# A change to a kernel

A Trainium2 kernel in raw Bass for eight cores. Each change is traced through the code before it is run; then its result is given, and at the end why.

## The inputs

The reference program's inputs, by name, type and shape, before any split over the cores:

~~~text
L0_attn_x: float32 [4, 4096, 2048]
L0_attn_wq_a: float32 [2048, 1536]
L0_attn_q_a_ln_w: float32 [1536]
L0_attn_wq_b: float32 [1536, 3072]
L0_attn_wkv_a: float32 [2048, 576]
L0_attn_kv_a_ln_w: float32 [512]
L0_attn_wkv_b: float32 [512, 4096]
L0_attn_wo: float32 [2048, 2048]
L0_ffn_W_router: float32 [2048, 8]
L0_ffn_We_gate: float32 [8, 2048, 1408]
L0_ffn_We_up: float32 [8, 2048, 1408]
L0_ffn_We_down: float32 [8, 1408, 2048]
L0_ffn_Ws_gate: float32 [2048, 2816]
L0_ffn_Ws_up: float32 [2048, 2816]
L0_ffn_Ws_down: float32 [2816, 2048]
~~~

## The kernel

This version passes the check below. Parts that the changes do not touch are left out, as marked.

~~~python
import numpy as np
from contextlib import ExitStack
import concourse.bass as bass
import concourse.mybir as mybir
from concourse.bass_utils import run_bass_kernel_spmd
F32 = mybir.dt.float32
BF16 = mybir.dt.bfloat16
I32 = mybir.dt.int32
AF = mybir.ActivationFunctionType
ALU = mybir.AluOpType
AX = mybir.AxisListType
B, S, H = 4, 4096, 2048
NH = 16
# ... lines 14 to 23 left out
E = 8
DE = 1408
DSH = 2816
TQ = 2048
NGA = S // 256
# ... lines 29 to 51 left out
wkva xa0 xa1 ropek wqa0 wqa1 wqa2 a_var a_std a_rs a_ln a_tr a_tv a_mm a_csq a_ks a_kst a_cn a_kc a_kp
a_qm a_qsq a_qs a_qst a_qn
qrope dmask wqn0 wqn1 wqp0 wqp1 wkvb0 wkvb1 c_skp c_one c_sc c_ex c_mk c_av c_pm c_pj c_qr c_sk c_kg c_gb c_gm
c_sq c_qg c_nr c_row c_on c_ot c_ov ost_0 ost_1
o_ld0 o_ld1 xd0 xd1 x2_st0 x2_st1 wo d_mm d_var d_std d_rs d_a d_x d_var2 d_std2 d_rs2 d_ln d_tr d_tv
ltm0 ltm1 wrt pre0 pre1 zx rcon e_rt e_sub e_ex e_oh e_rk e_sl e_ix tm0 tm1 tm2 tm3 sc0 sc1 sc2 sc3
# ... lines 58 to 68 left out
def units_to(h, st):
    pe_at = QP_AT if h < NH - 2 else ()
# ... lines 71 to 73 left out
def rope_before(h):
    return min(4 + 2 * h, 2 * NH)
# ... lines 76 to 79 left out
def build_program():
# ... lines 81 to 83 left out
    xb = din("xb", [S, H])
    wqa = din("wqa", [128, 12 * 2048])
    wqn = din("wqn", [QL, NH * DN])
    wqp = din("wqp", [QL, NH * DR])
    wkva = din("wkva", [128, 16 * 576])
    wkvb = din("wkvb", [KVL, NH * (DN + DV)])
    wo = din("wo", [128, NH * H])
    wrt = din("wrt", [H, E])
# ... lines 92 to 94 left out
    wsdp = din("wsdp", [128, NSF * H])
    zeros_in = din("zeros_in", [256, H // 2])
# ... lines 97 to 103 left out
    cosq_in = din("cosq", [128, TQ])
    sinqx_in = din("sinqx", [128, TQ])
    dmask_in = din("dmask", [2, 128, 128])
    gsel_in = din("gsel", [128, 512])
    out = nc.dram_tensor("out", [TQ, H], F32, kind="ExternalOutput").ap()
    o_scr = nc.dram_tensor("o_scr", [NH, DV, TQ], BF16, kind="Internal").ap()
    x2_scr = nc.dram_tensor("x2_scr", [TQ // 128, 128, H], F32, kind="Internal").ap()
    ln2tm_scr = nc.dram_tensor("ln2tm_scr", [TQ // 128, 128, H], BF16, kind="Internal").ap()
    xs_f = nc.dram_tensor("x_sorted", [NSLOT, H // 2], F32, kind="Internal").ap()
    x_sorted = xs_f.bitcast(BF16)
    y_scr = nc.dram_tensor("y_scr", [NSLOT, H], F32, kind="Internal").ap()
    wgu_scr = nc.dram_tensor("wgu_scr", [NF * E * 128, 4096], BF16, kind="Internal").ap()
    wd_scr = nc.dram_tensor("wd_scr", [4 * E * 128, NF * 512], BF16, kind="Internal").ap()
    wsgu_scr = nc.dram_tensor("wsgu_scr", [NSF, 128, 4096], BF16, kind="Internal").ap()
    wsd_scr = nc.dram_tensor("wsd_scr", [128, NSF * H], BF16, kind="Internal").ap()
    hs_scr = nc.dram_tensor("hs_scr", [8, 128, NSF, 256], BF16, kind="Internal").ap()
    wqn_r = wqn.rearrange("(qc p) m -> p qc m", p=128)
    wqp_r = wqp.rearrange("(qc p) m -> p qc m", p=128)
    wkvb_r = wkvb.rearrange("(cc p) m -> p cc m", p=128)
    o_r = o_scr.rearrange("h p q -> p h q")
    hs_w = hs_scr.rearrange("t p f n -> p f t n")
    with ExitStack() as es:
        s = {n: es.enter_context(nc.semaphore(n)) for n in SEMS}
        pst = [es.enter_context(nc.psum_tensor(f"ps{i}", [128, 512], F32)) for i in range(8)]
        ps = [t.ap() for t in pst]
# ... lines 129 to 134 stand in the diff
        gamq = sb(es, "gamq_sb", [QL // 128], F32)
        gamkv = sb(es, "gamkv_sb", [KVL // 128], F32)
        att = ExitStack()
        c_norm = sb(att, "c_norm", [KVL // 128, S], BF16, side="right")
# ... lines 139 to 148 stand in the diff
            kr_c = sb(sc, "kr_c", [256], F32, DR)
            kr_s = sb(sc, "kr_s", [256], F32, DR)
            sq_c = sb(sc, "sq_c", [4, 256], BF16)
            sq12 = sb(sc, "sq12", [12, 128], BF16)
            std_k = sb(sc, "std_k", [256], F32)
            std_q = sb(sc, "std_q", [128], F32)
            st6_a = sb(sc, "st6_a", [2, 4, 6], F32)
            mv_a = sb(sc, "mv_a", [2, 2], F32)
            vt_a = sb(sc, "vt_a", [2], F32)
            rstd_a = sb(sc, "rstd_a", [2], F32)
# ... lines 159 to 168 stand in the diff
            q_pe = sb(sc, "q_pe", [2, 2, TQ], BF16, DR + 1)
# ... lines 170 to 178 stand in the diff
            grow = sb(sc, "grow", [512], BF16)
            gblk = sb(sc, "gblk", [8], F32)
            gkp = sb(sc, "gkp", [1], F32)
            gmax = sb(sc, "gmax", [1], F32)
            shift = sb(sc, "shift", [1], F32)
            rs = sb(sc, "rs", [2], F32)
            o_n = sb(sc, "o_n", [4, 128], BF16)
# ... lines 186 to 191 stand in the diff
        c_b = rcon[:, 136:320].rearrange("p (b e) -> p b e", e=E)
        c_fo = rcon[:, 320:331]
        c_no = rcon[:, 331:335]
        c_k = rcon[:, 335:463].rearrange("p (e k) -> p e k", k=16)
        gate1 = sb(es, "gate1", [16], F32)
        gate2 = sb(es, "gate2", [16], F32)
        slot_i = sb(es, "slot_i", [2, 16], I32)
        wgu_i = sb(es, "wgu_i", [NBK, NF], I32)
        wd_i = sb(es, "wd_i", [NBK, 4], I32)
        ln2T = sb(lnt, "ln2T", [16, TQ], BF16)
        with ExitStack() as sc:
            wo_sb = sb(sc, "wo_sb", [16, H], BF16, side="right")
            o_sb0 = sb(sc, "o_sb0", [16, 512], BF16, side="right")
            o_sb1 = sb(sc, "o_sb1", [16, 512], BF16)
            o_sb = (o_sb0, o_sb1)
            x_d = sb(sc, "x_d", [2, H], F32)
            x2_d = sb(sc, "x2_d", [2, H], F32)
            ln2_bf = sb(sc, "ln2_bf", [2, H], BF16)
            st6_d = sb(sc, "st6_d", [2, 4, 6], F32)
            mv_d = sb(sc, "mv_d", [2, 2], F32)
            rs_d = sb(sc, "rs_d", [2, 4], F32)
        ffn_a = ExitStack()
        wsgu_sb = sb(ffn_a, "wsgu_sb", [2, 2, 16, 128], BF16)
        h_st = sb(ffn_a, "h_st", [2, TQ], BF16)
        ffn_b = ExitStack()
        wgu_sb = sb(ffn_b, "wgu_sb", [3, 2, 16, 128], BF16)
        wd_sb = sb(ffn_b, "wd_sb", [3, NF, 512], BF16)
        x_tm = sb(ffn_b, "x_tm", [2, H], BF16)
        xT = sb(ffn_b, "xT", [2, 16, BS], BF16)
        h_e = sb(ffn_b, "h_e", [2, NF, BS], BF16)
        y_st = sb(ffn_b, "y_st", [4, 512], F32)
# ... lines 223 to 229 stand in the diff
            eqm = sb(sc, "eqm", [16, E], F32)
            cand = sb(sc, "cand", [16, E], F32)
            oh1 = sb(sc, "oh1", [16, E], F32)
            oh2 = sb(sc, "oh2", [16, E], F32)
            oh_bf = sb(sc, "oh_bf", [16, E], BF16)
            slotv = sb(sc, "slotv", [16, E], F32)
            r16 = sb(sc, "r16", [6, 16], F32)
            cnt = sb(sc, "cnt", [E], F32)
            kcmp = sb(sc, "kcmp", [E, 16], F32)
            nblk = sb(sc, "nblk", [E], F32)
            cume = sb(sc, "cume", [E], F32)
            sbase = sb(sc, "sbase", [E], F32)
            bcmp = sb(sc, "bcmp", [NBK, E], F32)
            eb = sb(sc, "eb", [NBK], F32)
            widx_f = sb(sc, "widx_f", [NBK, NF], F32)
            didx_f = sb(sc, "didx_f", [NBK, 4], F32)
        ffn_b.close()
        ffn_a.close()
        lnt.close()
        stg = xT.rearrange("p a c t -> p (a c t)").rearrange("p (s n) -> p s n", n=H)
        with ExitStack() as sc:
            wsd_sb = sb(sc, "wsd_sb", [NSF, H], BF16)
            hs_t = sb(sc, "hs_t", [2, NSF, 256], BF16)
            y1_t = sb(sc, "y1_t", [H], F32)
            y2_t = sb(sc, "y2_t", [H], F32)
            acc = sb(sc, "acc", [2, H], F32)
            x2_sb = sb(sc, "x2_sb", [2, H], F32)
# ... lines 257 to 261 left out
        def sync_program(sy):
# ... lines 263 to 265 left out
            for j in range(NGA):
                for t in range(2):
                    if j:
                        sy.wait_ge(s["a_ln"], 2 * (j - 1) + t + 1)
                    r0 = 256 * j + 128 * t
                    sy.dma_start(out=x_a[:, t, :], in_=xb[r0:r0 + 128, :]).then_inc(s[f"xa{t}"], 16)
                if j:
                    sy.wait_ge(s["a_kp"], j)
# ... lines 274 to 282 left out
            for h in range(NH + 1):
                for g in range(4):
                    n = 4 * (h - 1) + g
                    if n >= 0:
                        sy.wait_ge(s["c_ov"], n + 1)
                        sy.dma_start(out=o_scr[h - 1][:, 512 * g:512 * (g + 1)], in_=o_buf[:, n % 2, :]).then_inc(s[f"ost_{n % 2}"], 16)
                    if n == 4 * NH - 4:
                        sy.wait_ge(s["c_pj"], units_before(NH - 1))
                        sy.wait_ge(s["ost_0"], 32 * NH - 16)
                        load_heads(0)
            sy.wait_ge(s["ost_0"], 32 * NH)
            sy.wait_ge(s["ost_1"], 32 * NH)
            load_heads(1)
            sy.dma_start(out=rcon, in_=rcon_in).then_inc(s["rcon"], 16)
            for t in range(2):
                sy.dma_start(out=x_d[:, t, :], in_=xb[256 * t:256 * t + 128, :]).then_inc(s[f"xd{t}"], 16)
            for t in range(16):
                if t % 4 == 0 and 4 <= t < 12:
                    sy.wait_ge(s["d_mm"], 4 * t)
                    load_heads(t // 4 + 1)
                sy.wait_ge(s["d_x"], t + 1)
                sy.dma_start(out=x2_scr[t], in_=x2_d[:, t % 2, :]).then_inc(s[f"x2_st{t % 2}"], 16)
                if t + 2 < 16:
                    r0 = 256 * (t + 2)
                    sy.dma_start(out=x_d[:, t % 2, :], in_=xb[r0:r0 + 128, :]).then_inc(s[f"xd{t % 2}"], 16)
                sy.wait_ge(s["d_ln"], t + 1)
                sy.dma_start(out=ln2tm_scr[t], in_=ln2_bf[:, t % 2, :]).then_inc(s[f"ltm{t % 2}"], 16)
            for i in range(2):
# ... lines 311 to 318 stand in the diff
                    sy.wait_ge(s["s_mm"], 8 * (f - 1))
                sy.dma_start(out=wsgu_sb[:, b].rearrange("p a c m -> p (a c m)"), in_=wsgu_scr[f]).then_inc(s[f"ws{b}"], 16)
            def store_shared(f):
                sy.wait_ge(s["s_hm"], 4 * (f + 1))
                sy.dma_start(out=hs_w[:, f], in_=h_st[:, f % 2, :].rearrange("p (t n) -> p t n", n=256)).then_inc(s[f"hst{f % 2}"], 16)
            shared_weights(0)
            shared_weights(1)
            for t in range(16):
                if t >= 4:
                    sy.wait_ge(s[f"sc{t % 4}"], 32 * (t // 4))
                if t % 4 == 0 and 0 < t // 4 < SF0:
                    store_shared(t // 4 - 1)
                    shared_weights(t // 4 + 1)
                sy.dma_start(out=stg[:, t % 4, :], in_=ln2tm_scr[t]).then_inc(s[f"tm{t % 4}"], 16)
            for f in range(3, SF0):
                store_shared(f)
                if f + 2 <= min(SF0, NSF - 1):
                    shared_weights(f + 2)
            for i in range(4):
                sy.wait_ge(s[f"sc{i}"], 128)
            for b in range(NBK):
                if b == 0:
                    sy.dma_start(out=x_tm[:, 0, :], in_=x_sorted[0:128, :]).then_inc(s["x_ld"], 16)
# ... lines 342 to 369 left out
                sy.dma_start(out=hs_t[:, tp % 2], in_=hs_scr[tp]).then_inc(s[f"hs{tp % 2}"], 16)
            load_hidden(0)
            load_hidden(1)
            for t in range(16):
                if t >= 2:
                    sy.wait_ge(s[f"ost{t % 2}"], 16 * (t // 2))
                sy.dma_start(out=x2_sb[:, t % 2, :], in_=x2_scr[t]).then_inc(s[f"x2l{t % 2}"], 16)
                if t >= 1:
                    sy.wait_ge(s["f_out"], t)
                    sy.dma_start(out=out[128 * (t - 1):128 * t, :], in_=x2_sb[:, (t - 1) % 2, :]).then_inc(s[f"ost{(t - 1) % 2}"], 16)
                if t % 2 == 0 and 4 <= t + 2 < 16:
                    load_hidden(t // 2 + 1)
            sy.wait_ge(s["f_out"], 16)
            sy.dma_start(out=out[128 * 15:, :], in_=x2_sb[:, 1, :]).then_inc(s["ost1"], 16)
            sy.wait_ge(s["ost0"], 128)
            sy.wait_ge(s["ost1"], 128)
        def gpsimd_program(gp):
            gp.dma_start(out=id_bf, in_=id_in).then_inc(s["cst_g"], 16)
            gp.dma_start(out=ones_bf, in_=ones_in).then_inc(s["cst_g"], 16)
            for i in range(4):
                gp.dma_start(out=wkva_sb[:, 4 * i:4 * i + 4, :].rearrange("p a m -> p (a m)"),
                             in_=wkva[:, 2304 * i:2304 * (i + 1)]).then_inc(s["wkva"], 16)
# ... lines 392 to 401 stand in the diff
                elif i < 120:
                    r = slice(128 * (i - 88), 128 * (i - 87))
                    gp.dma_start(out=wd_scr[r, :], in_=wedp[r, :]).then_inc(s[pb], 16)
                elif i < 142:
                    gp.dma_start(out=wsgu_scr[i - 120], in_=wsgu[i - 120]).then_inc(s[pb], 16)
                else:
                    r = slice(4096 * (i - 142), 4096 * (i - 141))
                    gp.dma_start(out=wsd_scr[:, r], in_=wsdp[:, r]).then_inc(s[pb], 16)
            for j in range(12):
# ... lines 411 to 422 stand in the diff
                    gp.wait_ge(s["c_pj"], units_before(h - 2))
                gp.dma_start(out=wqn_sb[:, b], in_=wqn_r[:, :, 128 * h:128 * (h + 1)]).then_inc(s[f"wqn{b}"], 16)
                gp.dma_start(out=wkvb_sb[:, b], in_=wkvb_r[:, :, 256 * h:256 * (h + 1)]).then_inc(s[f"wkvb{b}"], 16)
                if h % 2 == 0 and h // 2 + 1 < NH // 2:
                    pair_weights(h // 2 + 1)
            def pair_weights(p):
                if p >= 2:
                    gp.wait_ge(s["c_pj"], units_before(2 * p - 4))
                gp.dma_start(out=wqp_sb[:, p % 2], in_=wqp_r[:, :, 128 * p:128 * (p + 1)]).then_inc(s[f"wqp{p % 2}"], 16)
# ... lines 432 to 437 stand in the diff
            gp.wait_ge(s["c_pj"], units_before(NH - 1))
# ... lines 439 to 453 stand in the diff
                for k in range(2):
                    gp.indirect_dma_start(out=x_sorted, out_offset=I_OFF(ap=slot_i[:, k, t:t + 1], axis=0),
                                          in_=stg[:, t % 4, :], in_offset=None).then_inc(s[f"sc{t % 4}"], 16)
            def gate_up(b, f):
                m = NF * b + f
                if m >= 3:
                    gp.wait_ge(s["r_mm"], 2 * (m - 2))
                gp.indirect_dma_start(out=wgu_sb[:, m % 3].rearrange("p a c m -> p (a c m)"), out_offset=None,
                                      in_=wgu_scr, in_offset=I_OFF(ap=wgu_i[:, b, f:f + 1], axis=0)).then_inc(s[f"wgu{m % 3}"], 16)
            def down(b, n):
                k = 4 * b + n
                if k >= 3:
                    gp.wait_ge(s["r_dn"], 2 * (k - 2))
                gp.indirect_dma_start(out=wd_sb[:, k % 3].rearrange("p a m -> p (a m)"), out_offset=None,
                                      in_=wd_scr, in_offset=I_OFF(ap=wd_i[:, b, n:n + 1], axis=0)).then_inc(s[f"wd{k % 3}"], 16)
            for b in range(NBK):
                for f in range(NF):
                    gate_up(b, f)
                    if f in (2, 5, 8):
                        down(b, f // 3)
                down(b, 3)
            gp.wait_ge(s["r_dn"], 8 * NBK)
# ... lines 476 to 486 left out
        def tensor_program(pe):
            def compress(j, first, last):
                fm = fm_a[:, j % 2]
                for m in range(first, last):
# ... lines 491 to 496 left out
                    for dc in range(16):
                        ins = pe.matmul(dst, wkva_sb[:, dc, 128 * m:min(128 * (m + 1), 576)], fm[:, dc, :],
                                        start=(dc == 0), stop=(dc == 15))
                    ins.then_inc(s["a_mm"], 1)
            def turn_tokens(j):
                pe.wait_ge(s["a_ln"], 2 * j + 2)
                for k in range(4):
# ... lines 504 to 506 left out
                    for c in range(4):
                        for t in range(2):
                            ins = pe.transpose(psb[6 + k % 2][:, 256 * c + 128 * t:256 * c + 128 * (t + 1)],
                                               ln_a[:, t, 128 * (4 * k + c):128 * (4 * k + c + 1)], id_bf)
                    ins.then_inc(s["a_tr"], 1)
# ... lines 512 to 525 left out
            def queries_a(j):
                for m in range(12):
                    if j == 0 and m % 4 == 0:
                        pe.wait_ge(s[f"wqa{m // 4}"], 64)
                    if j and m % 4 == 0:
                        pe.wait_ge(s["a_qn"], 12 * (j - 1) + m + 4)
                    for dc in range(16):
                        ins = pe.matmul(ps[3 + m // 4][:, 128 * (m % 4):128 * (m % 4 + 1)], wqa_sb[:, m, dc, :],
                                        fm_a[:, j % 2, dc, 0:128], start=(dc == 0), stop=(dc == 15))
# ... lines 535 to 539 left out
            for j in range(NGA):
# ... lines 541 to 545 left out
                if j + 1 < NGA:
# ... lines 547 to 549 left out
            sum_queries(NGA - 1)
# ... lines 551 to 558 left out
            def free_bank7():
# ... lines 560 to 563 left out
                if on7["ot"]:
                    pe.wait_ge(s["c_ov"], on7["ot"])
            def keys(h, kb):
# ... lines 567 to 569 left out
                for cc in range(4):
                    ins = pe.matmul(bank, wkvb_sb[:, h % 2, cc, 0:128], c_norm[:, cc, 512 * kb:512 * (kb + 1)],
                                    start=(cc == 0), stop=(cc == 3))
                ins.then_inc(s["c_pm"], 1)
            def values(h, grp):
                bank = free_unit()
                for kt in range(4):
                    ki = 4 * grp + kt
                    for cc in range(4):
                        ins = pe.matmul(bank[:, 128 * kt:128 * (kt + 1)], c_norm[:, cc, 128 * ki:128 * (ki + 1)],
                                        wkvb_sb[:, h % 2, cc, 128:256], start=(cc == 0), stop=(cc == 3))
                ins.then_inc(s["c_pm"], 1)
            def queries(h, qg):
# ... lines 583 to 585 left out
                for qc in range(12):
                    ins = pe.matmul(bank, wqn_sb[:, h % 2, qc, :], qn[:, qc, 512 * qg:512 * (qg + 1)],
                                    start=(qc == 0), stop=(qc == 11))
                ins.then_inc(s["c_pm"], 1)
            def rope_queries(p, qg):
# ... lines 591 to 593 left out
                for qc in range(12):
                    ins = pe.matmul(bank, wqp_sb[:, p % 2, qc, :], qn[:, qc, 512 * qg:512 * (qg + 1)],
# ... lines 596 to 602 left out
            def query_norms(h):
# ... lines 604 to 606 left out
                for i in range(4):
                    pe.matmul(ps[7], gsel[:, i, :], sq_q[:, i, :], start=(i == 0), stop=False)
                    ins = pe.matmul(ps[7], gsel[0:DR + 1, i, :], sq_p[:, i, :], start=False, stop=(i == 3))
# ... lines 610 to 643 left out
            pe.wait_ge(s["a_qn"], 12 * NGA)
            pe.wait_ge(s["a_cn"], NGA)
            pe.wait_ge(s["dmask"], 32)
# ... lines 647 to 657 left out
            for h in range(NH):
# ... lines 659 to 661 left out
                for st in range(STEPS):
# ... lines 663 to 670 left out
                    if h + 1 < NH:
# ... lines 672 to 678 left out
                        if st in QP_AT and pair_units(h)[0] < NH // 2:
# ... lines 680 to 684 left out
            attend(NH - 1, STEPS - 2)
            attend(NH - 1, STEPS - 1)
            turn_heads(4 * NH - 1)
            pe.wait_ge(s["c_ov"], 4 * NH)
# ... lines 689 to 717 left out
            pe.wait_ge(s["wrt"], 16)
            for t in range(16):
                for dc in range(16):
                    ins = pe.matmul(ps[0][:, E * t:E * (t + 1)], ln2T[:, dc, 128 * t:128 * (t + 1)], wrt_sb[:, dc, :],
                                    start=(dc == 0), stop=(dc == 15))
            ins.then_inc(s["e_rt"], 1)
            def shared_group(f, g):
# ... lines 725 to 730 left out
                for part in range(2):
                    bank = ps[2 * (n % 2) + part]
                    for dc in range(16):
                        ins = pe.matmul(bank, wsgu_sb[:, f % 2, part, dc, :], ln2T[:, dc, tc], start=(dc == 0), stop=(dc == 15))
# ... lines 735 to 763 left out
            for b in range(NBK):
                pe.wait_ge(s["r_tv"], 4 * (b + 1))
                for f in range(NF):
# ... lines 767 to 770 left out
                    for part in range(2):
                        for dc in range(16):
                            ins = pe.matmul(ps[4 + m % 2][:, BS * part:BS * (part + 1)], wgu_sb[:, m % 3, part, dc, :],
                                            xT[:, b % 2, dc, :], start=(dc == 0), stop=(dc == 15))
# ... lines 775 to 806 left out
        def vector_program(ve):
# ... lines 808 to 811 left out
            def token_stats(j):
                for t in range(2):
                    ve.wait_ge(s[f"xa{t}"], 16 * (j + 1))
                    for k in range(4):
                        ins = ve.bn_stats(st6_a[:, t, k, :], x_a[:, t, 512 * k:512 * (k + 1)])
                own(ins)
                if j:
                    ve.wait_ge(s["a_ln"], 2 * j)
# ... lines 820 to 827 left out
            def take_tokens(j):
                for k in range(4):
                    ve.wait_ge(s["a_tr"], 4 * j + k + 1)
                    ve.tensor_copy(fm_a[:, j % 2, 4 * k:4 * k + 4, :].rearrange("p a t -> p (a t)"),
                                   psb[6 + k % 2]).then_inc(s["a_tv"], 1)
            def norm_queries(j):
                ve.wait_ge(s["a_qst"], j + 1)
                own(ve.reciprocal(std_q, std_q))
                for m in range(12):
                    ve.scalar_tensor_tensor(qn[:, m, 128 * j:128 * (j + 1)], ps[3 + m // 4][:, 128 * (m % 4):128 * (m % 4 + 1)],
                                            gamq[:, m:m + 1], std_q, ALU.mult, ALU.mult).then_inc(s["a_qn"], 1)
            def rope_keys(j):
# ... lines 840 to 842 left out
                ve.tensor_mul(kr_s[0:32, :], ps[2][32:64, 0:256], sinkx[32:64, :])
                ve.tensor_mul(kr_s[32:64, :], ps[2][0:32, 0:256], sinkx[0:32, :]).then_inc(s["a_kc"], 1)
                ve.wait_ge(s["a_kc"], j + 1)
                ve.tensor_add(k_pe[0:DR, 256 * j:256 * (j + 1)], kr_c, kr_s).then_inc(s["a_kp"], 1)
            def norm_keys(j):
                ve.wait_ge(s["a_kst"], j + 1)
                own(ve.reciprocal(std_k, std_k))
                for m in range(4):
                    ins = ve.scalar_tensor_tensor(c_norm[:, m, 256 * j:256 * (j + 1)],
                                                  ps[m // 2][:, 256 * (m % 2):256 * (m % 2) + 256],
                                                  gamkv[:, m:m + 1], std_k, ALU.mult, ALU.mult)
                ins.then_inc(s["a_cn"], 1)
            ve.memset(eps_r, EPS_RMS).then_inc(s["c_one"], 1)
            ve.wait_ge(s["cst_s"], 48)
            ve.wait_ge(s["cst_g"], 32)
            token_stats(0)
            token_scale(0)
            token_stats(1)
            take_tokens(0)
            token_scale(1)
            for j in range(NGA):
                if j:
                    norm_queries(j - 1)
# ... lines 866 to 875 stand in the diff
            unit = Count()
            def next_unit():
                n = unit.n
                unit.up()
                ve.wait_ge(s["c_pm"], n + 1)
                return ps[5 + n % 2]
            def take_keys(h, kb):
                bank = next_unit()
                ve.tensor_copy(knope[:, h % 2, 512 * kb:512 * (kb + 1)], bank).then_inc(s["c_pj"], 1)
            def take_values(h, grp):
                bank = next_unit()
                ve.tensor_copy(v_ext[:, h % 2, 4 * grp:4 * (grp + 1), 0:128],
                               bank.rearrange("p (a b) -> p a b", b=128)).then_inc(s["c_pj"], 1)
            def take_queries(h, qg):
                bank = next_unit()
                ve.tensor_copy(qnope[:, h % 2, 512 * qg:512 * (qg + 1)], bank).then_inc(s["c_pj"], 1)
            def take_rope(p, qg):
                qc = slice(512 * qg, 512 * (qg + 1))
                bank = next_unit()
                ve.tensor_mul(rope_c, bank, cosq[:, qc])
                for r in (0, 32, 64, 96):
                    ins = ve.tensor_mul(rope_s[r:r + 32, :], bank[r ^ 32:(r ^ 32) + 32, :], sinqx[r ^ 32:(r ^ 32) + 32, qc])
                ins.then_inc(s["c_pj"], 1)
# ... lines 899 to 919 left out
            def mask(h, st):
                g, kt = place(st)
                n = STEPS * h + st
                if kt // 2 >= 4 * g:
                    ve.wait_ge(s["c_ex"], n + 1)
                    ve.tensor_mul(pT[:, n % NPT, 0:128], pT[:, n % NPT, 0:128], masks[:, kt % 2, :]).then_inc(s["c_mk"], 1)
# ... lines 926 to 936 left out
            def take_heads(n):
# ... lines 938 to 940 left out
                ve.tensor_copy(o_buf[:, n % 2, :], psb[7][:, 0:512]).then_inc(s["c_ov"], 1)
# ... lines 942 to 946 left out
            ve.wait_ge(s["qrope"], 32)
            ve.wait_ge(s["dmask"], 32)
# ... lines 949 to 958 left out
            for h in range(NH):
                for st in range(STEPS):
# ... lines 961 to 968 left out
                    if h + 1 < NH:
# ... lines 970 to 975 left out
                        if st in QP_AT and pair_units(h)[0] < NH // 2:
# ... lines 977 to 981 left out
            normalise_heads(4 * NH - 1, 1)
            take_heads(4 * NH - 1)
            ve.wait_ge(s["c_ov"], 4 * NH)
            def attended_stats(t):
# ... lines 986 to 992 left out
                ve.tensor_scalar_add(rs_d[:, 0, 0:1], mv_d[:, 0, 1:2], EPS_LN).then_inc(s["d_var"], 1)
            def attended_scale(t):
                ve.wait_ge(s["d_std"], t + 1)
                own(ve.reciprocal(rs_d[:, 0, 1:2], rs_d[:, 0, 0:1]))
                ve.scalar_tensor_tensor(rs_d[:, 0, 2:3], mv_d[:, 0, 0:1], -1.0, rs_d[:, 0, 1:2],
                                        ALU.mult, ALU.mult).then_inc(s["d_rs"], 1)
            def residual(t):
                b = t % 2
                ve.wait_ge(s["d_a"], t + 1)
                ve.wait_ge(s[f"xd{b}"], 16 * (t // 2 + 1))
                ve.tensor_add(x2_d[:, b, :], x2_d[:, b, :], x_d[:, b, :]).then_inc(s["d_x"], 1)
                ve.wait_ge(s["d_x"], t + 1)
                for n in range(4):
                    ins = ve.bn_stats(st6_d[:, 1, n, :], x2_d[:, b, 512 * n:512 * (n + 1)])
                own(ins)
                own(ve.bn_aggr(mv_d[:, 1, :], st6_d[:, 1].rearrange("p a b -> p (a b)")))
                if t:
                    ve.wait_ge(s["d_ln"], t)
                ve.tensor_scalar_add(rs_d[:, 1, 0:1], mv_d[:, 1, 1:2], EPS_LN).then_inc(s["d_var2"], 1)
            def residual_scale(t):
                ve.wait_ge(s["d_std2"], t + 1)
                own(ve.reciprocal(rs_d[:, 1, 1:2], rs_d[:, 1, 0:1]))
                ve.scalar_tensor_tensor(rs_d[:, 1, 2:3], mv_d[:, 1, 0:1], -1.0, rs_d[:, 1, 1:2],
                                        ALU.mult, ALU.mult).then_inc(s["d_rs2"], 1)
            def take_ln2(t):
                for k in range(2):
                    ve.wait_ge(s["d_tr"], 2 * t + k + 1)
                    bank = psb[4 * ((t + 1) % 2) + k]
                    ve.tensor_copy(ln2T[:, 8 * k:8 * k + 8, 128 * t:128 * (t + 1)],
                                   bank.rearrange("p (a b) -> p a b", b=128)).then_inc(s["d_tv"], 1)
            for t in range(16):
                if t >= 3:
                    take_ln2(t - 3)
# ... lines 1026 to 1033 stand in the diff
            ve.wait_ge(s["d_tv"], 32)
            for i in range(2):
                ve.wait_ge(s[f"ltm{i}"], 128)
                ve.wait_ge(s[f"x2_st{i}"], 128)
            def over_e(v):
                return v.unsqueeze(2).broadcast_to([128, 16, E])
            ve.wait_ge(s["rcon"], 16)
            mx, m2, lo, tot, s1, s2 = [r16[:, i, :] for i in range(6)]
            e_all = c_e.unsqueeze(1).broadcast_to([128, 16, E])
            ve.tensor_copy(lt_bf, c_lt)
            ve.wait_ge(s["e_rt"], 1)
            own(ve.tensor_copy(lg.rearrange("p t e -> p (t e)"), ps[0][:, 0:128]))
            own(ve.reduce_max(mx, lg, axis=AX.X))
            ve.tensor_tensor(pexp, lg, over_e(mx), ALU.subtract).then_inc(s["e_sub"], 1)
            ve.wait_ge(s["e_ex"], 1)
            ve.reduce_sum(tot, pexp, axis=AX.X)
            own(ve.reduce_max(mx, pexp, axis=AX.X))
            ve.reciprocal(tot, tot)
            own(ve.tensor_tensor(eqm, pexp, over_e(mx), ALU.is_ge))
            own(ve.scalar_tensor_tensor(cand, eqm, -float(E), e_all, ALU.mult, ALU.add))
            own(ve.tensor_reduce(lo, cand, axis=AX.X, op=ALU.min))
            own(ve.tensor_tensor(oh1, cand, over_e(lo), ALU.is_equal))
            own(ve.scalar_tensor_tensor(lg, oh1, -1e30, pexp, ALU.mult, ALU.add))
# ... lines 1057 to 1149 left out
        def scalar_program(se):
            def token_std(j):
                se.wait_ge(s["a_var"], j + 1)
                se.sqrt(vt_a, vt_a).then_inc(s["a_std"], 1)
            def token_norm(j):
                se.wait_ge(s["a_rs"], j + 1)
                if j:
                    se.wait_ge(s["a_tr"], 4 * j)
                for t in range(2):
                    se.activation(ln_a[:, t, :], x_a[:, t, :], AF.Identity, bias=nmr_a[:, t:t + 1],
                                  scale=rstd_a[:, t:t + 1]).then_inc(s["a_ln"], 1)
            def square_compressed(j, half):
                se.wait_ge(s["a_mm"], 5 * j + 2 * half + 2)
                se.square(sq_c[:, 2 * half:2 * half + 2, :].rearrange("p a t -> p (a t)"), ps[half]).then_inc(s["a_csq"], 1)
            def std_queries(j):
                se.wait_ge(s["a_qs"], j + 1)
                if j:
                    se.wait_ge(s["a_qn"], 12 * j)
                se.activation(std_q, ps[2][:, 0:128], AF.Sqrt, bias=eps_r, scale=1.0 / QL).then_inc(s["a_qst"], 1)
            def std_keys(j):
                se.wait_ge(s["a_ks"], j + 1)
                if j:
                    se.wait_ge(s["a_cn"], j)
                se.activation(std_k, ps[2][:, 256:512], AF.Sqrt, bias=eps_r, scale=1.0 / KVL).then_inc(s["a_kst"], 1)
            def square_query(j, k):
                se.wait_ge(s["a_qm"], 12 * j + 4 * k + 4)
                se.square(sq12[:, 4 * k:4 * k + 4, :].rearrange("p a t -> p (a t)"), ps[3 + k]).then_inc(s["a_qsq"], 1)
            se.wait_ge(s["c_one"], 1)
            token_std(0)
            token_norm(0)
            token_std(1)
            token_norm(1)
            for j in range(NGA):
                square_compressed(j, 0)
                if j:
# ... lines 1185 to 1195 stand in the diff
                if n >= 10:
                    se.wait_ge(s["c_kg"], n - 1)
                se.square(sq_k[:, n % 2, :], src).then_inc(s["c_sk"], 1)
            def square_queries(h, i):
                qc = slice(512 * i, 512 * (i + 1))
                se.square(sq_q[:, i, :], qnope[:, h % 2, qc])
                se.square(sq_p[0:DR, i, :], q_pe[0:DR, h // 2 % 2, h % 2, qc]).then_inc(s["c_sq"], 1)
            def query_bound(h):
                se.wait_ge(s["c_qg"], h + 1)
                se.wait_ge(s["c_gm"], h + 1)
                if h:
                    se.wait_ge(s["c_row"], h)
                se.activation(grow, ps[7], AF.Sqrt, scale=gmax).then_inc(s["c_nr"], 1)
            def weigh(h, st):
                g, kt = place(st)
                n = STEPS * h + st
                nq = 512 - 128 * max(0, kt // 2 - 4 * g)
                if n >= NPT:
                    se.wait_ge(s["c_av"], n - NPT + 1)
                se.wait_ge(s["c_sc"], n + 1)
                se.activation(pT[:, n % NPT, 0:nq], ps[n % 3][:, 0:nq], AF.Exp, bias=shift, scale=SOFTMAX_SCALE).then_inc(s["c_ex"], 1)
            se.wait_ge(s["c_one"], 4)
            for kb in range(8):
# ... lines 1219 to 1229 left out
            for h in range(NH):
                base = units_before(h)
                for st in range(STEPS):
                    weigh(h, st)
                    if h + 1 < NH:
                        if st in KSQ_AT:
                            kb = KSQ_AT.index(st)
                            se.wait_ge(s["c_pj"], base + units_to(h, K_AT[kb]))
                            square_keys(16 + 8 * h + kb, knope[:, (h + 1) % 2, 512 * kb:512 * (kb + 1)])
                        if st in SQ_AT:
                            i = SQ_AT.index(st)
                            se.wait_ge(s["c_pj"], base + units_to(h, QN_AT[3]))
                            se.wait_ge(s["c_qr"], rope_before(h + 1))
                            if i == 0:
                                se.wait_ge(s["c_qg"], h + 1)
                            square_queries(h + 1, i)
                        if st == QG_AT:
                            query_bound(h + 1)
            def attended_norm(t):
                se.wait_ge(s["d_rs"], t + 1)
                if t >= 2:
                    se.wait_ge(s[f"x2_st{t % 2}"], 16 * (t // 2))
                for n in range(4):
                    ins = se.activation(x2_d[:, t % 2, 512 * n:512 * (n + 1)], ps[4 * (t % 2) + n], AF.Identity,
# ... lines 1254 to 1259 stand in the diff
                    se.wait_ge(s[f"ltm{t % 2}"], 16 * (t // 2))
                se.activation(ln2_bf[:, t % 2, :], x2_d[:, t % 2, :], AF.Identity,
                              bias=rs_d[:, 1, 2:3], scale=rs_d[:, 1, 1:2]).then_inc(s["d_ln"], 1)
            se.wait_ge(s["c_ov"], 4 * NH)
            for t in range(16):
                se.wait_ge(s["d_var"], t + 1)
                se.sqrt(rs_d[:, 0, 0:1], rs_d[:, 0, 0:1]).then_inc(s["d_std"], 1)
# ... lines 1267 to 1274 stand in the diff
            def shared_silu(f, g):
                n = 4 * f + g
                se.wait_ge(s["s_mm"], 2 * n + 1)
                if n >= 2:
                    se.wait_ge(s["s_hm"], n - 1)
                se.activation(sg_s[:, n % 2, :], ps[2 * (n % 2)], AF.Silu).then_inc(s["s_sg"], 1)
            for f in range(SF0):
                for g in range(4):
                    shared_silu(f, g)
            for b in range(NBK):
                for f in range(NF):
                    m = NF * b + f
                    se.wait_ge(s["r_mm"], 2 * m + 2)
                    if m >= 2:
                        se.wait_ge(s["r_hm"], m - 1)
                    se.activation(sg_r[:, m % 2, :], ps[4 + m % 2][:, 0:BS], AF.Silu).then_inc(s["r_sg"], 1)
                    if shared_here(b) and f in (2, 5, 8):
                        shared_silu(SF0 + b, f // 3)
                if shared_here(b):
                    shared_silu(SF0 + b, 3)
                for u in range(8 * b, 8 * b + 8):
                    se.wait_ge(s["r_dn"], u + 1)
                    if u >= 4:
                        se.wait_ge(s[f"yst{u % 4}"], 16 * (u // 4))
                    se.activation(y_st[:, u % 4, :], ps[6 + u % 2], AF.Copy).then_inc(s["y_ev"], 1)
            for t in range(16):
                se.wait_ge(s["f_var"], t + 1)
                se.sqrt(vt_e, vt_e).then_inc(s["f_std"], 1)
# ... lines 1303 to 1335 left out
def make_in_maps(inputs):
# ... lines 1337 to 1353 left out
    wsdp = np.ascontiguousarray(np.asarray(inputs["L0_ffn_Ws_down"], np.float32).reshape(NSF, 128, H).transpose(1, 0, 2))
# ... lines 1355 to 1366 left out
    wo0 = np.asarray(inputs["L0_attn_wo"], np.float32).reshape(NH, 128, H)
    wqb_h = np.asarray(inputs["L0_attn_wq_b"], np.float32).reshape(QL, NH, QH)
    gsel = np.zeros((128, 4, 128), np.float32)
    for i in range(4):
        gsel[:, i, 32 * i] = 1.0
    shared = dict(
        wqa=np.ascontiguousarray(wqa0.transpose(1, 2, 0, 3)).reshape(128, 12 * 2048),
        wqn=np.ascontiguousarray(wqb_h[:, :, :DN]).reshape(QL, NH * DN),
        wqp=np.ascontiguousarray(wqb_h[:, :, DN:]).reshape(QL, NH * DR),
        gsel=gsel.reshape(128, 512),
        wkva=np.ascontiguousarray(wkva0.transpose(1, 0, 2)).reshape(128, 16 * 576),
        wkvb=np.asarray(inputs["L0_attn_wkv_b"], np.float32),
        wo=np.ascontiguousarray(wo0.transpose(1, 0, 2)).reshape(128, NH * H),
        wrt=np.asarray(inputs["L0_ffn_W_router"], np.float32),
# ... lines 1381 to 1383 left out
        wsdp=wsdp.reshape(128, NSF * H),
        zeros_in=np.zeros((256, H // 2), np.float32),
# ... lines 1386 to 1389 left out
    for c in range(8):
# ... lines 1391 to 1393 left out
        dmask = np.stack([tri, np.full_like(tri, float(half))])
# ... lines 1395 to 1399 left out
        m["cosq"] = np.ascontiguousarray(np.tile(cos_t[:, rows], (2, 1)))
        m["sinqx"] = np.ascontiguousarray(np.tile(-sinm_t[:, rows], (2, 1)))
        m["dmask"] = dmask
# ... lines 1403 to 1405 left out
def kernel(**inputs):
# ... lines 1407 to 1411 left out
    out = np.empty((B, S, H), dtype=np.float32)
# ... lines 1413 to 1418 left out
~~~

## The check

Each version is built for the chip and then run in the instruction-level simulator with its race detector on. The run must end, and the outputs must be finite and agree with the reference within bounds. A version can fail by a data race, a semaphore race, a deadlock, NaN or inf, wrong values, a read of memory that it has not written, or a refusal by the build. The simulator fills memory that was never written with NaN and refuses most reads of bytes that still belong to an earlier tile.

## Change 1, to the kernel above

~~~diff
--- before.py
+++ after.py
@@ -129,6 +129,8 @@
         psb = [t.ap().bitcast(BF16) for t in pst]
         def sb(scope, name, free, dtype, parts=128, side="left"):
             return scope.enter_context(nc.sbuf_tensor(name, [parts] + list(free), dtype, side=side)).ap()
+        masks = sb(es, "masks", [2, 128], BF16)
+        gsel = sb(es, "gsel_sb", [4, 128], BF16)
         id_bf = sb(es, "id_bf", [128], BF16)
         id_f32 = sb(es, "id_f32", [128], F32)
         ones_bf = sb(es, "ones_bf", [128], BF16)
@@ -139,10 +141,10 @@
         qn = sb(att, "qn", [QL // 128, TQ], BF16, side="right")
         k_pe = sb(att, "k_pe", [S], BF16, DR + 1)
         with ExitStack() as sc:
+            x_a = sb(sc, "x_a", [2, H], F32)
+            ln_a = sb(sc, "ln_a", [2, H], BF16)
             wkva_sb = sb(sc, "wkva_sb", [16, 576], BF16)
             wqa_sb = sb(sc, "wqa_sb", [12, 16, 128], BF16)
-            x_a = sb(sc, "x_a", [2, H], F32)
-            ln_a = sb(sc, "ln_a", [2, H], BF16)
             fm_a = sb(sc, "fm_a", [2, 16, 256], BF16)
             cosk = sb(sc, "cosk_sb", [256], F32, DR)
             sinkx = sb(sc, "sinkx_sb", [256], F32, DR)
@@ -159,10 +161,11 @@
             nmr_a = sb(sc, "nmr_a", [2], F32)
             eps_r = sb(sc, "eps_r", [1], F32)
         with ExitStack() as sc:
+            wqn_sb = sb(sc, "wqn_sb", [2, 12, 128], BF16)
+            wqp_sb = sb(sc, "wqp_sb", [2, 12, 128], BF16)
+            wkvb_sb = sb(sc, "wkvb_sb", [2, 4, 256], BF16)
             cosq = sb(sc, "cosq_sb", [TQ], BF16)
             sinqx = sb(sc, "sinqx_sb", [TQ], BF16)
-            masks = sb(sc, "masks", [2, 128], BF16)
-            gsel = sb(sc, "gsel_sb", [4, 128], BF16)
             knope = sb(sc, "knope", [2, S], BF16)
             v_ext = sb(sc, "v_ext", [2, 32, 130], BF16)
             qnope = sb(sc, "qnope", [2, TQ], BF16)
@@ -170,9 +173,6 @@
             pT = sb(sc, "pT", [NPT, 512], BF16)
             rope_c = sb(sc, "rope_c", [512], F32)
             rope_s = sb(sc, "rope_s", [512], F32)
-            wqn_sb = sb(sc, "wqn_sb", [2, 12, 128], BF16)
-            wqp_sb = sb(sc, "wqp_sb", [2, 12, 128], BF16)
-            wkvb_sb = sb(sc, "wkvb_sb", [2, 4, 256], BF16)
             sq_k = sb(sc, "sq_k", [2, 512], BF16)
             sq_q = sb(sc, "sq_q", [4, 512], BF16)
             sq_p = sb(sc, "sq_p", [4, 512], BF16, DR + 1)
@@ -186,6 +186,7 @@
             o_buf = sb(sc, "o_buf", [2, 512], BF16)
         att.close()
         lnt = ExitStack()
+        wrt_sb = sb(es, "wrt_sb", [16, 8], BF16)
         rcon = sb(es, "rcon", [RC], F32)
         c_lt = rcon[:, 0:128]
         c_e = rcon[:, 128:136]
@@ -223,7 +224,6 @@
         sg_s = sb(ffn_b, "sg_s", [2, 512], BF16)
         sg_r = sb(ffn_b, "sg_r", [2, BS], BF16)
         with ExitStack() as sc:
-            wrt_sb = sb(sc, "wrt_sb", [16, 8], BF16)
             lt_bf = sb(sc, "lt_bf", [128], BF16)
             lg = sb(sc, "lg", [16, E], F32)
             pexp = sb(sc, "pexp", [16, E], F32)
@@ -311,8 +311,8 @@
                 sy.wait_ge(s[f"ltm{i}"], 128)
                 sy.wait_ge(s[f"x2_st{i}"], 128)
             sy.wait_ge(s["d_tv"], 32)
-            sy.wait_ge(s["pre0"], 16 * 78)
-            sy.wait_ge(s["pre1"], 16 * 75)
+            sy.wait_ge(s["pre0"], 16 * 77)
+            sy.wait_ge(s["pre1"], 16 * 76)
             def shared_weights(f):
                 b = f % 2
                 if f >= 2:
@@ -392,10 +392,12 @@
             for m in range(12):
                 gp.dma_start(out=wqa_sb[:, m].rearrange("p a m -> p (a m)"),
                              in_=wqa[:, 2048 * m:2048 * (m + 1)]).then_inc(s[f"wqa{m // 4}"], 16)
+            gp.dma_start(out=masks, in_=dmask_in.rearrange("j p n -> p j n")).then_inc(s["dmask"], 16)
+            gp.dma_start(out=gsel.rearrange("p i n -> p (i n)"), in_=gsel_in).then_inc(s["dmask"], 16)
             def copy_weights(i):
-                pb = f"pre{i // 5 % 2}"
-                if i % 5 == 0 and i >= 10:
-                    gp.wait_ge(s[pb], 80 * (i // 10))
+                pb = f"pre{i // 2 % 2}"
+                if i % 2 == 0 and i >= 4:
+                    gp.wait_ge(s[pb], 32 * (i // 4))
                 if i < 88:
                     r = slice(128 * i, 128 * (i + 1))
                     gp.dma_start(out=wgu_scr[r, :], in_=wegu[r, :]).then_inc(s[pb], 16)
@@ -411,12 +413,7 @@
                 gp.wait_ge(s["a_ln"], 2 * j + 6)
                 copy_weights(2 * j)
                 copy_weights(2 * j + 1)
-            gp.wait_ge(s["a_qn"], 12 * NGA)
-            gp.wait_ge(s["a_kp"], NGA)
-            gp.dma_start(out=cosq, in_=cosq_in).then_inc(s["qrope"], 16)
-            gp.dma_start(out=sinqx, in_=sinqx_in).then_inc(s["qrope"], 16)
-            gp.dma_start(out=masks, in_=dmask_in.rearrange("j p n -> p j n")).then_inc(s["dmask"], 16)
-            gp.dma_start(out=gsel.rearrange("p i n -> p (i n)"), in_=gsel_in).then_inc(s["dmask"], 16)
+            gp.wait_ge(s["a_ln"], 2 * NGA)
             def head_weights(h):
                 b = h % 2
                 if h >= 2:
@@ -432,6 +429,10 @@
             pair_weights(0)
             for h in range(NH):
                 head_weights(h)
+                if h == 0:
+                    gp.wait_ge(s["a_tr"], 4 * NGA)
+                    gp.dma_start(out=cosq, in_=cosq_in).then_inc(s["qrope"], 16)
+                    gp.dma_start(out=sinqx, in_=sinqx_in).then_inc(s["qrope"], 16)
                 for i in range(24 + 8 * h, min(32 + 8 * h, NPRE)):
                     copy_weights(i)
             copy_weights(NPRE - 1)
@@ -439,15 +440,16 @@
             for i in range(8):
                 gp.dma_start(out=wo_sb[:, 2 * i:2 * i + 2, :].rearrange("p a m -> p (a m)"),
                              in_=wo[:, 2 * H * i:2 * H * (i + 1)]).then_inc(s["wo"], 16)
+            gp.wait_ge(s["c_ov"], 4 * NH)
+            gp.dma_start(out=wrt_sb, in_=wrt.rearrange("(dc p) e -> p dc e", p=128)).then_inc(s["wrt"], 16)
             gp.wait_ge(s["d_tv"], 32)
             for i in range(2):
                 gp.wait_ge(s[f"ltm{i}"], 128)
                 gp.wait_ge(s[f"x2_st{i}"], 128)
-            gp.dma_start(out=wrt_sb, in_=wrt.rearrange("(dc p) e -> p dc e", p=128)).then_inc(s["wrt"], 16)
             gp.wait_ge(s["rcon"], 16)
             gp.wait_ge(s["zx"], 16 * NBK)
-            gp.wait_ge(s["pre0"], 16 * 78)
-            gp.wait_ge(s["pre1"], 16 * 75)
+            gp.wait_ge(s["pre0"], 16 * 77)
+            gp.wait_ge(s["pre1"], 16 * 76)
             gp.wait_ge(s["e_ix"], 1)
             for t in range(16):
                 gp.wait_ge(s[f"tm{t % 4}"], 16 * (t // 4 + 1))
@@ -866,10 +868,9 @@
                 rope_keys(j)
                 if j + 1 < NGA:
                     take_tokens(j + 1)
+                norm_keys(j)
                 if j + 2 < NGA:
                     token_stats(j + 2)
-                norm_keys(j)
-                if j + 2 < NGA:
                     token_scale(j + 2)
             norm_queries(NGA - 1)
             ve.wait_ge(s["a_qn"], 12 * NGA)
@@ -1026,8 +1027,9 @@
                 attended_stats(t)
                 attended_scale(t)
                 if t:
+                    residual(t - 1)
                     residual_scale(t - 1)
-                residual(t)
+            residual(15)
             residual_scale(15)
             for t in range(13, 16):
                 take_ln2(t)
@@ -1185,11 +1187,11 @@
                     std_queries(j - 1)
                 square_compressed(j, 1)
                 std_keys(j)
+                for k in range(3):
+                    square_query(j, k)
                 if j + 2 < NGA:
                     token_std(j + 2)
                     token_norm(j + 2)
-                for k in range(3):
-                    square_query(j, k)
             std_queries(NGA - 1)
             se.wait_ge(s["a_qn"], 12 * NGA)
             def square_keys(n, src):
@@ -1254,6 +1256,8 @@
                                         bias=rs_d[:, 0, 2:3], scale=rs_d[:, 0, 1:2])
                 ins.then_inc(s["d_a"], 1)
             def residual_norm(t):
+                se.wait_ge(s["d_var2"], t + 1)
+                se.sqrt(rs_d[:, 1, 0:1], rs_d[:, 1, 0:1]).then_inc(s["d_std2"], 1)
                 se.wait_ge(s["d_rs2"], t + 1)
                 if t >= 2:
                     se.wait_ge(s["d_tr"], 2 * (t - 1))
@@ -1267,8 +1271,6 @@
                 attended_norm(t)
                 if t:
                     residual_norm(t - 1)
-                se.wait_ge(s["d_var2"], t + 1)
-                se.sqrt(rs_d[:, 1, 0:1], rs_d[:, 1, 0:1]).then_inc(s["d_std2"], 1)
             residual_norm(15)
             se.wait_ge(s["e_sub"], 1)
             se.activation(pexp, pexp, AF.Exp).then_inc(s["e_ex"], 1)
~~~

### Trace

1. Hunks in order.
 - `masks`, `gsel` move to the outer stack `es`.
 - Phase A: `x_a`, `ln_a` go first. Attention: `wqn_sb`, `wqp_sb`, `wkvb_sb` go first, then `cosq`, `sinqx`.
 - `wrt_sb` moves to `es` after `att.close()`.
 - `pre0`/`pre1` totals become 77/76; copies alternate every 2 instead of 5.
 - gpsimd: `masks`/`gsel` load early; the `a_qn`, `a_kp` waits become `a_ln`, and `cosq`/`sinqx` load after `a_tr`.
 - gpsimd: the `wrt` load moves ahead of the `d_tv`, `ltm`, `x2_st` waits, behind `c_ov`.
 - Vector A: `norm_keys(j)` precedes `token_stats(j + 2)`. Vector D: `residual` lags one tile.
 - Scalar A: `square_query` precedes `token_std`. Scalar D: the second sqrt moves into `residual_norm`.

2. Space in phase A, bytes per partition. Right: `c_norm` 32768 + `qn` 49152 = 81920. Outer: masks 512, gsel 1024, identities 768, ones 256, gammas 64: 2624. `k_pe` 8192. Scope: 16384 + 8192 + 18432 + 49152 + 16384 + 4096 (four rope buffers) + 2048 + 3072 + 1024 + 512 + 192 + 44 = 119532. The total is 212268. The Trainium skill gives about 208 KiB usable, from 224 less 16 KiB: 212992. Rounding the small tensors to 32 bytes adds about 150, so it fits by a few hundred bytes.

3. Space in phase D. Outer 2624, wrt 256, rcon at least 1852, gates 128, `slot_i` 128, `wgu_i` 23*11*4 = 1012, `wd_i` 368; `ln2T` 65536; right side 65536 + 16384; left `o_sb1`, `x_d`, `x2_d` 3*16384, `ln2_bf` 8192, statistics about 240. That is about 211.4 thousand bytes, below 212992. RC itself is left out; the printed slices end at 463.
 With BS = 256 (`stg` needs 8192 elements of `xT`), the FFN plus router scratch comes to about 209 thousand bytes. It fits.

4. Do the early weight loads hit live phase A data? Both scopes start after `k_pe`. Weights: 6144 + 6144 + 4096 = 16384, exactly `x_a`. Then `cosq` + `sinqx` = 8192, exactly `ln_a`.
 `gp.wait_ge(s["a_ln"], 2 * NGA)` is 32: two increments for each of 16 groups. The last `a_ln` follows `a_rs`, hence the last bn_stats, and the activation is itself the last reader of `x_a`; its loads were waited on through `xa`. `pair_weights(0)`, `head_weights(0)` and the nested `pair_weights(1)` stay in this region. Closed.
 `cosq` waits `a_tr` 64, attached to each batch's last transpose, and the Trainium skill's TensorE page has matmuls complete in program order; no `ln_a` reader remains. Closed.

5. Do the other shifted attention buffers (`knope` through `rope_s`) overrun phase A? Vector and scalar both print `wait_ge(s["a_qn"], 12 * NGA)` before attention. The last `a_qn` follows `a_qst`, `a_qs` and the PE's query sums. PE printed waits `a_qn` and `a_cn` too. `rope_c` and `pT` writers come after those waits. Closed.

6. `masks` and `gsel` have private bytes, the gpsimd queue permits the F32 to BF16 cast, and both readers still wait `dmask` 32. `cosq` is read by vector after `qrope` 32. Closed.

7. Copy counts. `NPRE` is 142 + 22*2048/4096 = 153, issued 0..23, then 24 + 8h up to 151, then 152. Indices 0,1 mod 4 go to `pre0`: 76 + 1 = 77; the others 76. Trips: i=4 waits `pre0` 32 (0 and 1); i=6 waits `pre1` 32; i=152 waits `pre0` 32*38 = 1216 = 16*76. Each wait asks for everything issued so far on that semaphore, so no partial DMA completions can meet it. Closed, finals included.

8. Phase A order. Could `token_scale(j+2)` wait in a circle? It needs `a_std` from scalar, now after `square_query(j, 2)`, which needs `a_qm` 12j+12. For j >= 1, PE `queries_a(j)` waits only `a_qn` up to 12j, from `norm_queries(j-1)` at the top of vector trip j. `turn_tokens(j+1)` needs `a_ln` 2j+4, from scalar trip j-1.
 `norm_keys(j)` needs `std_keys(j)`, earlier in scalar trip j. At j=0 and j=15 nothing new is needed. `sq12` is overwritten only after `std_queries(j-1)` waited `a_qs`. Lines 541 to 549 give the PE order and are left out; the printed waits show no circle.

9. Phase D at t=0: vector does statistics and scale; scalar sqrt and norm. At t=1: statistics(1), scale(1), then `residual(0)` waiting `d_a` 1; scalar does `attended_norm(1)`, then `residual_norm(0)` waiting `d_var2` 1, issuing `d_std2`, waiting `d_rs2` 1. At t=15: `residual(14)` waits `d_ln` 14, from scalar trip 14. Tail: `residual(15)` waits `d_ln` 15, from `residual_norm(14)` in scalar trip 15; `residual_norm(15)` follows. No circle.

10. `attended_stats(t)` no longer follows the `d_a` t wait in `residual(t-1)`. Does it clobber scalars in use? It writes `rs_d[:, 0, 0:1]`, while `attended_norm(t-1)` reads slots 1 and 2. Those are rewritten in `attended_scale(t)` after `d_std` t+1, which scalar issues after `attended_norm(t-1)`; the skill calls the ScalarE queue strict FIFO. Slot 0 was last written by scalar's sqrt and read by vector's own reciprocal, after `d_std` t. Statistics read bank group t%2, the earlier norm the other group. Closed.
 `x2_d[t%2]`: scalar rewrites it at t after `x2_st` for t-2; `residual_norm(t-2)` ran in trip t-1 and bn_stats preceded `d_var2`. `x_d` is reloaded after `d_x`. Sync's load for tile t-1 comes in its trip t-3. Closed.

11. `wrt_sb` lies on the first 256 bytes of `k_pe`. The load waits `c_ov` 64, which follows the last attention output on PE and so every score read. It leaves the router scratch, so the old `ltm`/`x2_st` protection is not needed for its bytes. Closed for memory.

12. The PE's `wait_ge(s["wrt"], 16)` formerly implied `d_tv` 32, because the load stood behind it. Now `wrt` can arrive during D. The router matmuls read `ln2T` and write `ps[0]`, which `take_ln2(15)` also reads. An own PE wait on `d_tv` is required; the place for it, lines 689 to 717, is left out. No printed line shows it missing, and vector, sync and gpsimd each print their own `d_tv` 32 wait at this boundary. This stays open.

13. Weighing. The overlays, counts, orders and space all close on printed lines. The riskiest new access is the weight write over `x_a`, closed by `gp.wait_ge(s["a_ln"], 2 * NGA)`. The remaining risk is step 12, which would be a data race on `ln2T` or `ps[0]`, with the thin phase A space margin next. The forecast is a pass.

Verdict before the run: it passes the check (chance of passing: 73 in 100).

### Result

The version failed with a data race.

~~~text
RaceCondition: Single-core race (core 0)
WRITE(x2_d) without proper synchronization with prior op READ(o_buf) that updates ost_0 to 512, but this WRITE only waited on ost_0 >= 496. The prior op is SDMA packets on HWDGE queue of SP (qSPDynamicHW) engines 0,1,2,3,4,5,6,7,8,9,10,11,12,13,14,15 (#156 on engine 0).
Prior Instruction I-312 :  SP DMACopy out=[dt.bfloat16@o_scr_set+3933184:[[2048, 128], [1, 512]]] in=[dt.bfloat16@o_buf_set:[[1024, 128], [1, 512]]] queue=qSPDynamicHW mode=Copy oob_is_err=True cce_op=AluOpType.bypass single_packet=False ant_dge_precooked=True  update:S[ost_0]+=16
Current Instruction I-52876 : ACT Activation out=[dt.float32@x2_d_set+2560:[[4096, 128], [1, 512]]] in=[dt.float32@ps5_set:[[512, 128], [1, 512]], dt.float32@rs_d_set+2:[[8, 128], [1, 1]], dt.float32@rs_d_set+1:[[8, 128], [1, 1]], 0] func=ActivationFunctionType.Identity 
~~~

## Trying a fix

The write is `attended_norm(1)`, n=1: offset 2560 is 2048 + 512, from `ps5`. It lands on `o_buf` slot 0, read by the store of head 15, group 2, which takes `ost_0` to 512; only 496 is ordered before it. `c_ov` 64 orders the producers, not this store's read. Previously `residual(0)` waited `xd0` before `attended_stats(1)`, and sync issues that load after `ost_0`/`ost_1` 32*NH. Moving `residual(t - 1)` behind `attended_scale(t)` removed that cover. Scalar must wait for both counts itself; placed before phase D, this keeps the lag. The same slip, a borrowed wait lost, threatens the router: the `wrt` load no longer stands behind `d_tv` 32. As lines 689 to 717 are left out, a missing PE wait is only likely; one is added.

~~~diff
--- before.py
+++ after.py
@@ -719,4 +719,5 @@
             pe.wait_ge(s["d_tv"], 32)
             pe.wait_ge(s["wrt"], 16)
+            pe.wait_ge(s["d_tv"], 32)
             for t in range(16):
                 for dc in range(16):
@@ -1266,4 +1267,6 @@
                               bias=rs_d[:, 1, 2:3], scale=rs_d[:, 1, 1:2]).then_inc(s["d_ln"], 1)
             se.wait_ge(s["c_ov"], 4 * NH)
+            se.wait_ge(s["ost_0"], 32 * NH)
+            se.wait_ge(s["ost_1"], 32 * NH)
             for t in range(16):
                 se.wait_ge(s["d_var"], t + 1)
~~~

Each slot has 32 stores, so both counts end at exactly 512. The stores need only `c_ov`, so the new scalar waits close no circle. Every scalar write of `x2_d` then follows the reads of `o_buf`. PE's `d_tv` 32 comes from vector's last copies, which need nothing later from PE. No space changes. What remains is a fault in the left-out phase D lines or past them that the first race hid; a pass is likely. Chance of passing: 85 in 100.

The patched version passed the check.

The run confirms that the race on `x2_d` is gone; the patched version was not run on a chip. The ACT waits cure the fault. They also hold ACT's part of tile 0 behind the last stores, although the message concerns only tile 1. The router was not threatened: the first line of the patch's own diff is an unchanged `pe.wait_ge(s["d_tv"], 32)`, directly before the wait for `wrt`. The PE wait that the try adds repeats it and orders nothing new. "The stores need only `c_ov`" is false: the last three also follow `sy.wait_ge(s["c_pj"], units_before(NH - 1))` and `ost_0` 496, which closes no circle.

## Why change 1 failed

Bytes may be rewritten once the reads and writes of their former owner are ordered before the write. The message reports a write that breaks this rule, and the Trainium skill's DMA page says that only the full completion count shows a transfer finished.

Before the change, ACT also ended trip 0 with a wait for `d_var2` 1, a second path through `residual(0)`; the change moved that wait behind `attended_norm(1)`. A chip could store overwritten heads if the store were still reading when that write came; this was not run.

The trace in hindsight. Step 10 went wrong: "`x2_d[t%2]`: scalar rewrites it at t after `x2_st` for t-2". The guard is `if t >= 2`, so it says nothing about the first write of tile 1, and nothing about the earlier owner of those bytes. Step 9 traced that same trip only for a circle.

Steps 4, 5 and 11 checked overlays of moved buffers. No step asked which attention buffer lies under `x2_d`, or which waits `residual(0)` had lent to `d_rs` 2. Step 13's claim that the overlays close is therefore false, and so is its claim that the remaining risk is step 12.

Step 12's open question on `ln2T` and `ps[0]` is not the fault in the message. The wait that step 12 asked for already stood in the left-out lines, as the context of the patch shows, so that question closes without the patch.

To carry over. When a call that contains a wait is moved later on one engine, list what each increment that now comes before the call had implied through that wait, including DMA reads of a former buffer in the reused bytes, and check the trips that the `t >= 2` guards skip.
